# A change to a kernel

A Trainium2 kernel in Tile for eight cores. Each change is traced through the code before it is run; then its result is given, and at the end why.

## The inputs

From the reference program:

~~~python
kernel_name = 'mk_xattn_ffn_d1_seqx_r4_3297f5'
~~~

The reference program's inputs, by name, type and shape, before any split over the cores:

~~~text
x: bfloat16 [32, 256, 256]
ctx_1024: bfloat16 [32, 77, 256]
L0_xattn_Wq: bfloat16 [256, 256]
L0_xattn_bq: bfloat16 [256]
L0_xattn_Wk: bfloat16 [256, 256]
L0_xattn_bk: bfloat16 [256]
L0_xattn_Wv: bfloat16 [256, 256]
L0_xattn_bv: bfloat16 [256]
L0_xattn_Wo: bfloat16 [256, 256]
L0_xattn_bo: bfloat16 [256]
L0_ffn_w1_w: bfloat16 [1024, 256]
L0_ffn_w1_s: bfloat16 [1024]
L0_ffn_w2_w: bfloat16 [1024, 256]
L0_ffn_w2_s: bfloat16 [1024]
L0_ffn_h1_w: bfloat16 [1024, 1024]
L0_ffn_h1_s: bfloat16 [1024]
L0_ffn_h2_w: bfloat16 [1024, 1024]
L0_ffn_h2_s: bfloat16 [1024]
L0_ffn_w3_w: bfloat16 [256, 1024]
L0_ffn_w3_s: bfloat16 [256]
~~~

## The kernel

This version passes the check below.

~~~python
from concourse import mybir
import concourse.bass as bass
AF = mybir.ActivationFunctionType
ALU = mybir.AluOpType
BF = mybir.dt.bfloat16
F32 = mybir.dt.float32
I32 = mybir.dt.int32
AX = mybir.AxisListType
ALL = ("core_a", "core_b", "hbm")
P = 128
NB = 4
TK = 77
H = 8
NEG = -1.0e30
EPS = 1e-5
SCALE = 32.0 ** -0.5
def input_shard_spec():
    return {
        "x": (ALL, None, None),
        "ctx_1024": (ALL, None, None),
        "L0_ffn_w1_w": (ALL, None),
        "L0_ffn_w1_s": (ALL,),
        "L0_ffn_w2_w": (ALL, None),
        "L0_ffn_w2_s": (ALL,),
        "L0_ffn_h1_w": (ALL, None),
        "L0_ffn_h1_s": (ALL,),
        "L0_ffn_h2_w": (ALL, None),
        "L0_ffn_h2_s": (ALL,),
        "L0_ffn_w3_w": (None, ALL),
    }
def _merge(main, side, ratio):
    acc = 0.0
    for _ in main:
        acc += ratio
        while acc >= 1.0 and side is not None:
            acc -= 1.0
            if next(side, "end") == "end":
                side = None
    if side is not None:
        for _ in side:
            pass
def _chain(*gs):
    for g in gs:
        yield from g
def _zip(*gs):
    gs = list(gs)
    while gs:
        for g in list(gs):
            if next(g, "end") == "end":
                gs.remove(g)
            else:
                yield
def _run(g, n=None):
    while n is None or n > 0:
        if next(g, "end") == "end":
            return
        if n is not None:
            n -= 1
def kernel(tc, ins, outs):
    nc = tc.nc
    out = outs[0]
    x_in = ins["x"]
    ctx_in = ins["ctx_1024"]
    NT = 2 * NB
    with (
        tc.sbuf_pool(name="const", bufs=1) as cp,
        tc.sbuf_pool(name="work", bufs=2) as wp,
        tc.psum_pool(name="psf", bufs=4) as psf,
        tc.psum_pool(name="pss", bufs=2) as pss,
        tc.psum_pool(name="pst", bufs=2) as pst,
    ):
        ENG = mybir.EngineType
        order = tc.manual_schedule(engines={ENG.PE, ENG.Activation, ENG.DVE, ENG.Pool})
        order.__enter__()
        nc.scalar.preload_act_table_set("natural_log_exp_and_others")
        xs = cp.tile([P, NB, 2, 256], BF, name="xs")
        cx = cp.tile([TK, NB, 256], BF, name="cx")
        wn = {n: cp.tile([P, 2, 256], BF, name="n_" + n) for n in ("Wq", "Wk", "Wv", "Wo")}
        bias = cp.tile([P, 2, 2], BF, name="bias")
        bo = cp.tile([P, 256], BF, name="bo")
        bv = cp.tile([TK, 256], BF, name="bv")
        sc = cp.tile([P, 6], BF, name="sc")
        wnat = cp.tile([P, 2560], BF, name="wnat")
        w3nat = cp.tile([P, 2, P], BF, name="w3nat")
        offs = {"w1": (0, 256), "w2": (256, 256), "h1": (512, 1024), "h2": (1536, 1024)}
        ident = cp.tile([P, P], BF, name="ident")
        nc.vector.memset(ident[:], 1.0)
        nc.gpsimd.affine_select(out=ident[:], in_=ident[:], pattern=[[-1, P]], compare_op=ALU.is_equal,
                                fill=0.0, base=0, channel_multiplier=1)
        def ldw(e, n):
            e.dma_start(out=wn[n][:], in_=ins["L0_xattn_" + n].rearrange("(t p) d -> p t d", p=P))
        def ldf(e, n):
            o, w = offs[n]
            e.dma_start(out=wnat[:, o:o + w], in_=ins[f"L0_ffn_{n}_w"][:])
        def lds(e, n):
            i = list(offs).index(n)
            e.dma_start(out=sc[:, i:i + 1], in_=ins[f"L0_ffn_{n}_s"].rearrange("(p o) -> p o", o=1))
        nc.sync.dma_start(out=xs[:, 0], in_=x_in[0].rearrange("(t p) d -> p t d", p=P))
        ldw(nc.scalar, "Wk")
        nc.sync.dma_start(out=cx[:], in_=ctx_in.rearrange("b k d -> k b d"))
        ldw(nc.scalar, "Wq")
        ldf(nc.sync, "w1")
        ldf(nc.sync, "w2")
        lds(nc.sync, "w1")
        lds(nc.sync, "w2")
        ldf(nc.sync, "h1")
        ldw(nc.sync, "Wv")
        ldw(nc.sync, "Wo")
        ldf(nc.sync, "h2")
        nc.sync.dma_start(out=w3nat[:], in_=ins["L0_ffn_w3_w"].rearrange("(t p) i -> p t i", p=P))
        nc.sync.dma_start(out=xs[:, 1:NB], in_=x_in[1:NB].rearrange("b (t p) d -> p b t d", p=P))
        for i, n in enumerate(("bk", "bq")):
            nc.gpsimd.dma_start(out=bias[:, i], in_=ins["L0_xattn_" + n].rearrange("(t p) -> p t", p=P))
        lds(nc.gpsimd, "h1")
        lds(nc.gpsimd, "h2")
        w12a = cp.tile([P, 8, 4, P], BF, name="w12a")
        h1a = cp.tile([P, 8, 8, P], BF, name="h1a")
        h2a = cp.tile([P, 8, 8, P], BF, name="h2a")
        w3a = cp.tile([P, 8, 256], BF, name="w3a")
        oall = cp.tile([P, NT, 8, 256], BF, name="oall")
        groups = [list(range(8))]
        NSEND = 6
        coll_cm = tc.collective(replica_groups=groups, shared_outs=[w12a[:], h1a[:], h2a[:], w3a[:], oall[:]],
                                sems=4 + NSEND)
        coll = coll_cm.__enter__()
        kflat = cp.tile([P, NB, 8 * TK], BF, name="kblk")
        kblk = kflat[:].rearrange("p b (m j k) -> p b m j k", m=2, j=4)
        nc.vector.memset(kflat[:, 0].bitcast(I32), 0)
        mask = cp.tile([P, 4, TK], BF, name="mask")
        nc.vector.memset(mask[:], 0.0)
        vext = cp.tile([TK, NB, H, 33], BF, name="vext")
        nc.vector.memset(vext[:, :, :, 32:33], 1.0)
        epst = cp.tile([P, 1], F32, name="epst")
        nc.vector.memset(epst[:], EPS)
        biasf = cp.tile([P, 2, 2], F32, name="biasf")
        nc.vector.memset(kflat[:, 1:NB].bitcast(I32), 0)
        def ln_rstd(srcs, act):
            return ln_fin(ln_stats(srcs), len(srcs), act)
        def behind(inst, first):
            tc.add_manual_dep(inst.ins, first.ins.name,
                              mybir.DependencyInfo(mybir.DependencyClass.NoSync, mybir.DependencyReason.DATA),
                              reason="engine order")
        def ln_stats(srcs, after=None):
            n = len(srcs)
            st = wp.tile([P, n, 6], F32, name=f"st{n}", bufs=4)
            mv = wp.tile([P, n, 2], F32, name=f"mv{n}", bufs=4)
            for i, s_ in enumerate(srcs):
                bi = nc.vector.bn_stats(out=st[:, i], in_=s_)
                if after is not None:
                    behind(bi, after)
                nc.vector.bn_aggr(out=mv[:, i], in_=st[:, i])
            return mv
        def ln_fin(mv, n, act):
            y = wp.tile([P, n], I32, name=f"y{n}", bufs=4)
            yf = y[:].bitcast(F32)
            a = wp.tile([P, n], F32, name=f"a{n}", bufs=4)[:]
            if act:
                nc.scalar.activation(out=a, in_=mv[:, :, 1], func=AF.Ln, bias=epst[:])
                nc.scalar.activation(out=yf, in_=a, func=AF.Exp, scale=-0.5)
            else:
                e = nc.gpsimd
                v = wp.tile([P, n], F32, name=f"v{n}", bufs=4)[:]
                e.tensor_scalar(out=v, in0=mv[:, :, 1], scalar1=EPS, scalar2=None, op0=ALU.add)
                e.tensor_scalar(out=y[:], in0=v.bitcast(I32), scalar1=-0.5, scalar2=1597463007.0,
                                op0=ALU.mult, op1=ALU.add)
                for _ in range(2):
                    e.tensor_tensor(out=a, in0=yf, in1=yf, op=ALU.mult)
                    e.tensor_tensor(out=a, in0=a, in1=v, op=ALU.mult)
                    e.tensor_scalar(out=a, in0=a, scalar1=-0.5, scalar2=1.5, op0=ALU.mult, op1=ALU.add)
                    e.tensor_tensor(out=yf, in0=a, in1=yf, op=ALU.mult)
            return mv, yf
        def ln_apply(dst, src, mvy, i):
            mv, yf = mvy
            return nc.vector.tensor_scalar(out=dst, in0=src, scalar1=mv[:, i, 0:1], scalar2=yf[:, i:i + 1],
                                    op0=ALU.subtract, op1=ALU.mult)
        def evac(e, dst, src):
            if e is nc.scalar:
                nc.scalar.copy(out=dst, in_=src)
            else:
                return nc.vector.tensor_copy(out=dst, in_=src)
        def transp2(dst, src, eng):
            ps = pst.tile([P, 2, P], BF, name="pT", tag="t")
            for k in range(2):
                nc.tensor.transpose(ps[:, k], src[:, k * P:(k + 1) * P], ident[:])
            return evac(eng, dst, ps[:])
        wT = {n: cp.tile([P, 2, 256], BF, name="t_" + n) for n in wn}
        wt_ps = {}
        def wtrans(n, ev=True):
            ps = psf.tile([P, 2, 256], BF, name="pWT", tag="f")
            for t in range(2):
                for k in range(2):
                    nc.tensor.transpose(ps[:, k, t * P:(t + 1) * P], wn[n][:, t, k * P:(k + 1) * P], ident[:])
            wt_ps[n] = ps
            if ev:
                wt_evac(n)
        def wt_evac(n):
            nc.scalar.copy(out=wT[n][:], in_=wt_ps[n][:])
        cT = cp.tile([P, 2, NB, TK], BF, name="cT")
        def ctx_T(b0, n, eng):
            pc = psf.tile([P, 2, NB, 80], BF, name="pc", tag="f")
            for i in range(n):
                for k in range(2):
                    nc.tensor.transpose(pc[:, k, i, 0:TK], cx[:, b0 + i, k * P:(k + 1) * P], ident[0:TK, 0:TK])
            evac(eng, cT[:, :, b0:b0 + n], pc[:, :, 0:n, 0:TK])
        def kproj(b0, n, m, eng):
            pk = psf.tile([P, NB, TK], F32, name="pk", tag="f")
            for k in range(2):
                nc.tensor.matmul(pk[:, 0:n], wT["Wk"][:, k, m * P:(m + 1) * P], cT[:, k, b0:b0 + n],
                                 start=k == 0, stop=k == 1)
            for j in range(4):
                r = slice(32 * j, 32 * j + 32)
                if eng is nc.scalar:
                    nc.scalar.activation(out=kblk[r, b0:b0 + n, m, j, :], in_=pk[r, 0:n], func=AF.Identity,
                                         bias=biasf[r, 0, m:m + 1])
                else:
                    nc.vector.tensor_scalar(out=kblk[r, b0:b0 + n, m, j, :], in0=pk[r, 0:n],
                                            scalar1=biasf[r, 0, m:m + 1], scalar2=None, op0=ALU.add)
        def vproj(b):
            pv = psf.tile([TK, 256], F32, name="pv", tag="f")
            for k in range(2):
                nc.tensor.matmul(pv[:], cT[:, k, b], wT["Wv"][:, k], start=k == 0, stop=k == 1)
            nc.vector.tensor_tensor(
                out=vext[:, b, :, 0:32], in0=pv[:].rearrange("p (h d) -> p h d", d=32),
                in1=bv[:].rearrange("p (h d) -> p h d", d=32), op=ALU.add)
        xb = cp.tile([P, NT, 256], F32, name="xb")
        x1s, xT1s = {}, {}
        def resid(e, ts, after=None):
            for t in ts:
                i = e.tensor_tensor(out=xb[:, t], in0=xs[:, t // 2, t % 2], in1=bo[:], op=ALU.add)
                if after is not None:
                    behind(i, after)
        def s_xhat(st, t, mvy, i):
            st["xh"] = wp.tile([P, 256], BF, name="xh", bufs=3)
            ln_apply(st["xh"][:], xs[:, t // 2, t % 2], mvy, i)
        def s_xT(st, t):
            st["xT"] = wp.tile([P, 2, P], BF, name="xT", bufs=3)
            transp2(st["xT"][:], st["xh"], nc.vector)
        def s_q(st, t):
            pq = pst.tile([P, 2, P], F32, name="pq", tag="t")
            for m in range(2):
                for k in range(2):
                    nc.tensor.matmul(pq[:, m], wT["Wq"][:, k, m * P:(m + 1) * P], st["xT"][:, k],
                                     start=k == 0, stop=k == 1)
            st["qT"] = wp.tile([P, 2, P], BF, name="qT", bufs=3)
            nc.vector.tensor_tensor(out=st["qT"][:], in0=pq[:],
                                    in1=biasf[:, 1].unsqueeze(2).to_broadcast([P, 2, P]), op=ALU.add)
        def s_S(st, t, m):
            b = t // 2
            if m == 0:
                st["Sm"] = wp.tile([P, H, TK], BF, name="Sm", bufs=3)
                st["Pm"] = wp.tile([P, H, TK], BF, name="Pm", bufs=3)
            S = pss.tile([P, 4, TK], F32, name="S")
            hs = slice(4 * m, 4 * m + 4)
            pe_mask = t == 0
            if pe_mask:
                nc.tensor.matmul(S[:], ident[:], mask[:], start=True, stop=False)
            nc.tensor.matmul(S[:], st["qT"][:, m], kflat[:, b, 4 * TK * m:4 * TK * (m + 1)], start=not pe_mask, stop=True)
            if t % 2 == 0 and not pe_mask:
                nc.vector.tensor_tensor(out=S[:], in0=S[:], in1=mask[:], op=ALU.add)
            st["S", m] = S
        def s_mx(st, m):
            st["mx", m] = wp.tile([P, 4, 1], F32, name="mx", bufs=4)
            nc.vector.tensor_reduce(out=st["mx", m][:, :, 0], in_=st["S", m][:], axis=AX.X, op=ALU.max)
        def s_sub(st, m):
            nc.vector.tensor_tensor(out=st["Sm"][:, 4 * m:4 * m + 4], in0=st["S", m][:],
                                    in1=st["mx", m][:].to_broadcast([P, 4, TK]), op=ALU.subtract)
        def s_exp(st, h0, h1):
            nc.scalar.activation(out=st["Pm"][:, h0:h1], in_=st["Sm"][:, h0:h1], func=AF.Exp, scale=SCALE)
        def s_PT(st, t, m, eng=None):
            if m == 0:
                st["PT"] = wp.tile([TK, H, P], BF, name="PT", bufs=3)
            hs = slice(4 * m, 4 * m + 4)
            pP = pst.tile([TK, 4, P], BF, name="pP", tag="t")
            for h in range(4):
                nc.tensor.transpose(pP[:, h], st["Pm"][:, 4 * m + h], ident[:])
            evac(eng or (nc.vector if m else nc.scalar), st["PT"][:, hs], pP[:])
        def s_PV(st, t):
            s_PV1(st, t)
            s_PV2(st)
        def s_PV1(st, t):
            pO = pst.tile([P, H, 33], F32, name="pO", tag="t")
            for h in range(H):
                nc.tensor.matmul(pO[:, h], st["PT"][:, h], vext[:, t // 2, h], start=True, stop=True)
            st["pO"] = pO
        def s_PV2(st):
            pO = st["pO"]
            rz = wp.tile([P, H, 1], F32, name="rz", bufs=3)
            nc.vector.reciprocal(out=rz[:], in_=pO[:, :, 32:33])
            st["O"] = wp.tile([P, H, 32], BF, name="O", bufs=3)
            nc.vector.tensor_tensor(out=st["O"][:], in0=pO[:, :, 0:32], in1=rz[:].to_broadcast([P, H, 32]), op=ALU.mult)
        def s_OT(st, t):
            st["OT"] = wp.tile([P, 2, P], BF, name="OT", bufs=3)
            transp2(st["OT"][:], st["O"][:].rearrange("p h d -> p (h d)"), nc.scalar)
        def s_Wo(st, t):
            py = pst.tile([P, 256], F32, name="py", tag="t")
            for k in range(2):
                nc.tensor.matmul(py[:], st["OT"][:, k], wT["Wo"][:, k], start=k == 0, stop=k == 1)
            st["py"] = py
        def s_x1(st, t):
            x1s[t] = wp.tile([P, 256], F32, name="x1", bufs=6)
            nc.vector.tensor_tensor(out=x1s[t][:], in0=st["py"][:], in1=xb[:, t], op=ALU.add)
        def s_x1hat(st, t, mvy, i):
            st["xh1"] = wp.tile([P, 256], BF, name="xh1", bufs=3)
            return ln_apply(st["xh1"][:], x1s[t][:], mvy, i)
        def ln_in(ts):
            return ln_fin(ln_stats([xs[:, t // 2, t % 2] for t in ts]), len(ts), False)
        sts = [{} for _ in range(NT)]
        def pre_ln(ts):
            mvy = ln_in(ts)
            yield
            yield
            yield
            for i, t in enumerate(ts):
                s_xhat(sts[t], t, mvy, i)
                yield
        def pre_q(ts):
            for f in (s_xT, s_q):
                for t in ts:
                    f(sts[t], t)
                    yield
        def att2(ts, dsts, fill):
            both = [(sts[t], t) for t in ts]
            for m in range(2):
                for st, t in both:
                    s_S(st, t, m)
                    s_mx(st, m)
                    s_sub(st, m)
                    yield
            yield
            for st, t in both:
                s_exp(st, 0, H)
            yield
            for m in range(2):
                for st, t in both:
                    s_PT(st, t, m)
                    yield
            for f in (s_PV, s_OT):
                for st, t in both:
                    f(st, t)
                    yield
            for st, t in both:
                s_Wo(st, t)
                s_x1(st, t)
                yield
            mvy2 = ln_rstd([x1s[t][:] for t in ts], False)
            yield
            yield from fill
            for i, (st, t) in enumerate(both):
                s_x1hat(st, t, mvy2, i)
            yield
            for (st, t), d in zip(both, dsts):
                transp2(d, st["xh1"], nc.vector)
                yield
        cur = {}
        def f_in(ts, n_fill=0):
            N = len(ts) * P
            G = 512 // N
            xT1 = xT1s[ts]
            hT = wp.tile([P, 8, N], BF, name="hT", tag="hg", bufs=6)
            cur[ts] = hT
            for mp in range(8 // G):
                p1 = psf.tile([P, G, N], F32, name="p1", tag="f")
                p2 = psf.tile([P, G, N], F32, name="p2", tag="f")
                for pp, w0 in ((p1, 0), (p2, 2)):
                    for i in range(G):
                        for k in range(2):
                            nc.tensor.matmul(pp[:, i], w12a[:, G * mp + i, w0 + k], xT1[:, k], start=k == 0, stop=k == 1)
                    if w0 == 0:
                        th = wp.tile([P, G, N], BF, name="th", tag="th", bufs=3)
                        nc.scalar.activation(out=th[:], in_=p1[:], func=AF.Tanh, scale=0.5)
                        yield
                u = wp.tile([P, G, N], F32, name="u", tag="u", bufs=3)
                nc.vector.scalar_tensor_tensor(out=u[:], in0=th[:], scalar=1.0, in1=p1[:], op0=ALU.add, op1=ALU.mult)
                nc.vector.tensor_tensor(out=hT[:, G * mp:G * mp + G], in0=u[:], in1=p2[:], op=ALU.mult)
                yield
            if n_fill > 0:
                yield
        def f_hid(ts, wa):
            N = len(ts) * P
            G = 512 // N
            src = cur[ts]
            g = wp.tile([P, 8, N], BF, name="g", tag="hg", bufs=6)
            for mp in range(8 // G):
                p1 = psf.tile([P, G, N], F32, name="p1", tag="f")
                for i in range(G):
                    for k in range(8):
                        nc.tensor.matmul(p1[:, i], wa[:, G * mp + i, k], src[:, k], start=k == 0, stop=k == 7)
                        if (i * 8 + k + 1) * N % 1024 == 0 and (i, k) != (G - 1, 7):
                            yield
                nc.scalar.activation(out=g[:, G * mp:G * mp + G], in_=p1[:], func=AF.Gelu)
                yield
            cur[ts] = g
        sem_i = [4]
        ov = out.rearrange("(r q) t d -> r q t d", r=8).rearrange("r q (t p) d -> (q t) p r d", p=P)
        def f_out(ts):
            n = len(ts)
            ob = wp.tile([P, n, 256], BF, name=f"ob{n}")
            p3 = psf.tile([P, 2, 256], F32, name="p3", tag="f")
            src = cur[ts]
            for i, t in enumerate(ts):
                for k in range(8):
                    nc.tensor.matmul(p3[:, i], src[:, k, i * P:(i + 1) * P], w3a[:, k], start=k == 0, stop=k == 7)
                nc.vector.tensor_tensor(out=ob[:, i], in0=p3[:, i], in1=x1s[t][:], op=ALU.add)
                yield
            recv = coll.sems[sem_i[0]]
            sem_i[0] += 1
            dst = oall[:, ts[0]:ts[0] + n]
            inc = coll.remote_dma_broadcast_einops(dst, ob[:], remote_sem=recv, repeat="R p t f -> S p t R f")
            coll.wait_inc(recv, inc, acquire=[dst])
            for t in ts:
                nc.sync.dma_start(out=ov[t], in_=oall[:, t])
        diag = cp.tile([P, 6, P], BF, name="diag")
        mine = []
        def mk_diag(e, i, n, f=None):
            e.tensor_tensor(out=diag[:, i:i + n], in0=ident[:].unsqueeze(1).to_broadcast([P, n, P]),
                            in1=sc[:, i:i + n].unsqueeze(2).to_broadcast([P, n, P]), op=ALU.mult)
        def shard_T(i, o, nblk, mt, m0, eng):
            ps = psf.tile([P, nblk, P], F32, name="pw", tag="f")
            for k in range(nblk):
                s_ = wnat[:, o + k * P:o + (k + 1) * P] if i < 4 else w3nat[:, k]
                d_ = i + k if i == 4 else (i + k // 2 if i == 0 else i)
                nc.tensor.matmul(ps[:, k], s_, diag[:, d_], start=True, stop=True)
            if eng is None:
                nc.scalar.copy(out=mt[:, 0:2], in_=ps[:, 0:2])
                nc.scalar.mul(out=mt[:, 2:4], in_=ps[:, 2:4], mul=0.5)
            else:
                evac(eng, mt[:, m0:m0 + nblk], ps[:])
        mt12 = cp.tile([P, 4, P], BF, name="mine12")
        mth1 = cp.tile([P, 8, P], BF, name="mineh1")
        mth2 = cp.tile([P, 8, P], BF, name="mineh2")
        mt3 = cp.tile([P, 2, P], BF, name="mine3")
        def send(pi, dst, mt):
            if pi < 3:
                inc = coll.remote_dma_broadcast_einops(dst[:], mt[:], remote_sem=coll.sems[pi], repeat="R p k f -> S p R k f")
            else:
                inc = coll.remote_dma_broadcast_einops(dst[:], mt[:].rearrange("p k f -> p (k f)"),
                                                       remote_sem=coll.sems[pi], repeat="R p f -> S p R f")
            mine.append((pi, inc, dst))
        def xT1_for(ts):
            tl = wp.tile([P, 2, len(ts) * P], BF, name=f"xT1_{len(ts)}", bufs=4)
            xT1s[ts] = tl
            return [tl[:, :, i * P:(i + 1) * P] for i in range(len(ts))]
        (d1,) = xT1_for((1,))
        (d0,) = xT1_for((0,))
        A, B = {}, {}
        mvA = ln_stats([xs[:, 0, 1]])
        mvB = ln_stats([xs[:, 0, 0]])
        wtrans("Wk", False)
        ctx_T(0, 1, nc.vector)
        yA = ln_fin(mvA, 1, True)
        yB = ln_fin(mvB, 1, True)
        wt_evac("Wk")
        s_xhat(A, 1, yA, 0)
        s_xhat(B, 0, yB, 0)
        nc.vector.tensor_copy(out=biasf[:, 0], in_=bias[:, 0])
        wtrans("Wq")
        s_xT(A, 1)
        mk_diag(nc.gpsimd, 0, 2)
        mk_diag(nc.gpsimd, 2, 1)
        kproj(0, 1, 0, nc.vector)
        kproj(0, 1, 1, nc.scalar)
        nc.vector.tensor_copy(out=biasf[:, 1], in_=bias[:, 1])
        nc.gpsimd.affine_select(out=mask[:], in_=mask[:], pattern=[[0, 4], [-1, TK]], compare_op=ALU.is_ge,
                                fill=NEG, base=0, channel_multiplier=1)
        nc.gpsimd.dma_start(out=bv[:], in_=ins["L0_xattn_bv"][:].partition_broadcast(TK))
        s_q(A, 1)
        s_xT(B, 0)
        shard_T(0, 0, 4, mt12, 0, None)
        send(0, w12a, mt12)
        nc.gpsimd.dma_start(out=bo[:], in_=ins["L0_xattn_bo"][:].partition_broadcast(P))
        nc.gpsimd.dma_start(out=sc[:, 4:6], in_=ins["L0_ffn_w3_s"].rearrange("(t p) -> p t", p=P))
        mk_diag(nc.gpsimd, 3, 1)
        resid(nc.gpsimd, (1, 0))
        s_S(A, 1, 0)
        s_S(A, 1, 1)
        s_mx(A, 0)
        s_mx(A, 1)
        s_sub(A, 0)
        s_sub(A, 1)
        wtrans("Wv")
        s_exp(A, 0, 4)
        s_exp(A, 4, 8)
        s_q(B, 0)
        vproj(0)
        s_PT(A, 1, 0)
        s_PT(A, 1, 1)
        mv23 = ln_stats([xs[:, 1, 0], xs[:, 1, 1]])
        wtrans("Wo")
        shard_T(2, 512, 4, mth1, 0, nc.scalar)
        s_PV(A, 1)
        shard_T(2, 1024, 4, mth1, 4, nc.scalar)
        send(1, h1a, mth1)
        mk_diag(nc.gpsimd, 4, 2)
        s_S(B, 0, 0)
        s_OT(A, 1)
        y23 = ln_fin(mv23, 2, True)
        s_xhat(sts[2], 2, y23, 0)
        s_mx(B, 0)
        s_S(B, 0, 1)
        s_sub(B, 0)
        s_Wo(A, 1)
        s_x1(A, 1)
        mvA = ln_stats([x1s[1][:]])
        s_mx(B, 1)
        s_exp(B, 0, 4)
        yA = ln_fin(mvA, 1, True)
        s_sub(B, 1)
        s_x1hat(A, 1, yA, 0)
        s_xhat(sts[3], 3, y23, 1)
        s_exp(B, 4, 8)
        nc.scalar.preload_act_table_set("gelu_and_others")
        shard_T(3, 1536, 4, mth2, 0, nc.scalar)
        gate = transp2(d1, A["xh1"], nc.vector)
        s_PT(B, 0, 0, nc.vector)
        s_PT(B, 0, 1, nc.vector)
        shard_T(3, 2048, 4, mth2, 4, nc.scalar)
        send(2, h2a, mth2)
        shard_T(4, 0, 2, mt3, 0, nc.scalar)
        send(3, w3a, mt3)
        for pi, inc, dst in mine:
            coll.wait_inc(coll.sems[pi], inc, acquire=[dst[:]])
        resid(nc.gpsimd, range(2, 4))
        f1 = f_in((1,))
        s_PV(B, 0)
        _run(f1, 2)
        s_OT(B, 0)
        _run(f1, 1)
        s_Wo(B, 0)
        _run(f1, 1)
        s_x1(B, 0)
        yB = ln_rstd([x1s[0][:]], False)
        resid(nc.gpsimd, range(4, NT))
        pq = pre_q((2, 3))
        ctx_T(1, 3, nc.scalar)
        _run(pq, 1)
        kproj(1, 3, 0, nc.scalar)
        vproj(1)
        f1 = f_hid((1,), h1a)
        _run(f1, 1)
        _run(pq, 1)
        _run(f1, 1)
        kproj(1, 3, 1, nc.vector)
        _run(f1, 1)
        s_x1hat(B, 0, yB, 0)
        _run(f1, 1)
        _run(pq, 1)
        _run(f1, 2)
        transp2(d0, B["xh1"], nc.vector)
        _run(pq, 1)
        _run(f1)
        def v23():
            vproj(2)
            yield
            vproj(3)
            yield
        d = xT1_for((2, 3))
        _merge(_chain(f_in((0,), 1), f_hid((1,), h2a), f_hid((0,), h1a), f_hid((0,), h2a),
                      f_out((1,)), f_out((0,))), _chain(att2((2, 3), d, v23()), pre_ln((4, 5))), 1.0)
        d = xT1_for((4, 5))
        _merge(_chain(f_in((2, 3), 1), f_hid((2, 3), h1a), f_hid((2, 3), h2a), f_out((2, 3))),
               _chain(pre_q((4, 5)), att2((4, 5), d, pre_ln((6, 7)))), 0.85)
        d = xT1_for((6,)) + xT1_for((7,))
        _merge(_chain(f_in((4, 5), 1), f_hid((4, 5), h1a), f_hid((4, 5), h2a), f_out((4, 5))),
               _chain(pre_q((6, 7)), att2((6, 7), d, iter((0, 0, 0)))), 0.75)
        _run(_chain(f_in((6,)), f_hid((6,), h1a), f_in((7,)), f_hid((6,), h2a), f_hid((7,), h1a), f_out((6,)),
                    f_hid((7,), h2a), f_out((7,))))
        order.__exit__(None, None, None)
        coll_cm.__exit__(None, None, None)
~~~

## The check

Each version is built for the chip and then run in the instruction-level simulator with its race detector on. The run must end, and the outputs must be finite and agree with the reference within bounds. A version can fail by a data race, a semaphore race, a deadlock, NaN or inf, wrong values, a read of memory that it has not written, or a refusal by the build. The simulator fills memory that was never written with NaN and refuses most reads of bytes that still belong to an earlier tile. Tile gives a tile its slot at its first write; tiles of one tag take their slots in the order in which the code first writes them, while other ready work may be reordered; a deadlock over slots is found when the kernel is built.

## Change 1, to the kernel above

~~~diff
--- before.py
+++ after.py
@@ -305,54 +305,8 @@
         def ln_in(ts):
             return ln_fin(ln_stats([xs[:, t // 2, t % 2] for t in ts]), len(ts), False)
         sts = [{} for _ in range(NT)]
-        def pre_ln(ts):
-            mvy = ln_in(ts)
-            yield
-            yield
-            yield
-            for i, t in enumerate(ts):
-                s_xhat(sts[t], t, mvy, i)
-                yield
-        def pre_q(ts):
-            for f in (s_xT, s_q):
-                for t in ts:
-                    f(sts[t], t)
-                    yield
-        def att2(ts, dsts, fill):
-            both = [(sts[t], t) for t in ts]
-            for m in range(2):
-                for st, t in both:
-                    s_S(st, t, m)
-                    s_mx(st, m)
-                    s_sub(st, m)
-                    yield
-            yield
-            for st, t in both:
-                s_exp(st, 0, H)
-            yield
-            for m in range(2):
-                for st, t in both:
-                    s_PT(st, t, m)
-                    yield
-            for f in (s_PV, s_OT):
-                for st, t in both:
-                    f(st, t)
-                    yield
-            for st, t in both:
-                s_Wo(st, t)
-                s_x1(st, t)
-                yield
-            mvy2 = ln_rstd([x1s[t][:] for t in ts], False)
-            yield
-            yield from fill
-            for i, (st, t) in enumerate(both):
-                s_x1hat(st, t, mvy2, i)
-            yield
-            for (st, t), d in zip(both, dsts):
-                transp2(d, st["xh1"], nc.vector)
-                yield
         cur = {}
-        def f_in(ts, n_fill=0):
+        def f_in(ts, by_tanh=False):
             N = len(ts) * P
             G = 512 // N
             xT1 = xT1s[ts]
@@ -361,19 +315,26 @@
             for mp in range(8 // G):
                 p1 = psf.tile([P, G, N], F32, name="p1", tag="f")
                 p2 = psf.tile([P, G, N], F32, name="p2", tag="f")
+                th = wp.tile([P, G, N], BF, name="th", tag="th", bufs=3)
+                cuts = [(0, G)] if mp < 8 // G - 1 else [(0, G // 2), (G // 2, G)]
                 for pp, w0 in ((p1, 0), (p2, 2)):
                     for i in range(G):
                         for k in range(2):
                             nc.tensor.matmul(pp[:, i], w12a[:, G * mp + i, w0 + k], xT1[:, k], start=k == 0, stop=k == 1)
                     if w0 == 0:
-                        th = wp.tile([P, G, N], BF, name="th", tag="th", bufs=3)
-                        nc.scalar.activation(out=th[:], in_=p1[:], func=AF.Tanh, scale=0.5)
+                        for c0, c1 in cuts:
+                            nc.scalar.activation(out=th[:, c0:c1], in_=p1[:, c0:c1], func=AF.Tanh if by_tanh else AF.Silu,
+                                                 scale=0.5 if by_tanh else 1.0)
                         yield
-                u = wp.tile([P, G, N], F32, name="u", tag="u", bufs=3)
-                nc.vector.scalar_tensor_tensor(out=u[:], in0=th[:], scalar=1.0, in1=p1[:], op0=ALU.add, op1=ALU.mult)
-                nc.vector.tensor_tensor(out=hT[:, G * mp:G * mp + G], in0=u[:], in1=p2[:], op=ALU.mult)
-                yield
-            if n_fill > 0:
+                if by_tanh:
+                    u = wp.tile([P, G, N], F32, name="u", tag="u", bufs=2)
+                    nc.vector.scalar_tensor_tensor(out=u[:], in0=th[:], scalar=1.0, in1=p1[:], op0=ALU.add, op1=ALU.mult)
+                    nc.vector.scalar_tensor_tensor(out=hT[:, G * mp:G * mp + G], in0=u[:], scalar=0.5, in1=p2[:],
+                                                   op0=ALU.mult, op1=ALU.mult)
+                else:
+                    for c0, c1 in cuts:
+                        nc.vector.tensor_tensor(out=hT[:, G * mp + c0:G * mp + c1], in0=th[:, c0:c1], in1=p2[:, c0:c1],
+                                                op=ALU.mult)
                 yield
         def f_hid(ts, wa):
             N = len(ts) * P
@@ -420,11 +381,7 @@
                 s_ = wnat[:, o + k * P:o + (k + 1) * P] if i < 4 else w3nat[:, k]
                 d_ = i + k if i == 4 else (i + k // 2 if i == 0 else i)
                 nc.tensor.matmul(ps[:, k], s_, diag[:, d_], start=True, stop=True)
-            if eng is None:
-                nc.scalar.copy(out=mt[:, 0:2], in_=ps[:, 0:2])
-                nc.scalar.mul(out=mt[:, 2:4], in_=ps[:, 2:4], mul=0.5)
-            else:
-                evac(eng, mt[:, m0:m0 + nblk], ps[:])
+            evac(eng, mt[:, m0:m0 + nblk], ps[:])
         mt12 = cp.tile([P, 4, P], BF, name="mine12")
         mth1 = cp.tile([P, 8, P], BF, name="mineh1")
         mth2 = cp.tile([P, 8, P], BF, name="mineh2")
@@ -465,7 +422,7 @@
         nc.gpsimd.dma_start(out=bv[:], in_=ins["L0_xattn_bv"][:].partition_broadcast(TK))
         s_q(A, 1)
         s_xT(B, 0)
-        shard_T(0, 0, 4, mt12, 0, None)
+        shard_T(0, 0, 4, mt12, 0, nc.scalar)
         send(0, w12a, mt12)
         nc.gpsimd.dma_start(out=bo[:], in_=ins["L0_xattn_bo"][:].partition_broadcast(P))
         nc.gpsimd.dma_start(out=sc[:, 4:6], in_=ins["L0_ffn_w3_s"].rearrange("(t p) -> p t", p=P))
@@ -484,7 +441,6 @@
         vproj(0)
         s_PT(A, 1, 0)
         s_PT(A, 1, 1)
-        mv23 = ln_stats([xs[:, 1, 0], xs[:, 1, 1]])
         wtrans("Wo")
         shard_T(2, 512, 4, mth1, 0, nc.scalar)
         s_PV(A, 1)
@@ -493,8 +449,6 @@
         mk_diag(nc.gpsimd, 4, 2)
         s_S(B, 0, 0)
         s_OT(A, 1)
-        y23 = ln_fin(mv23, 2, True)
-        s_xhat(sts[2], 2, y23, 0)
         s_mx(B, 0)
         s_S(B, 0, 1)
         s_sub(B, 0)
@@ -506,63 +460,113 @@
         yA = ln_fin(mvA, 1, True)
         s_sub(B, 1)
         s_x1hat(A, 1, yA, 0)
-        s_xhat(sts[3], 3, y23, 1)
+        mv23 = ln_stats([xs[:, 1, 0], xs[:, 1, 1]])
         s_exp(B, 4, 8)
-        nc.scalar.preload_act_table_set("gelu_and_others")
-        shard_T(3, 1536, 4, mth2, 0, nc.scalar)
-        gate = transp2(d1, A["xh1"], nc.vector)
+        transp2(d1, A["xh1"], nc.vector)
+        y23 = ln_fin(mv23, 2, True)
+        nc.scalar.preload_act_table_set("silu_and_others")
         s_PT(B, 0, 0, nc.vector)
         s_PT(B, 0, 1, nc.vector)
-        shard_T(3, 2048, 4, mth2, 4, nc.scalar)
+        f1 = f_in((1,))
+        _run(f1, 1)
+        shard_T(3, 1536, 4, mth2, 0, nc.scalar)
+        s_PV(B, 0)
+        _run(f1, 1)
+        shard_T(3, 2048, 4, mth2, 4, nc.vector)
         send(2, h2a, mth2)
-        shard_T(4, 0, 2, mt3, 0, nc.scalar)
-        send(3, w3a, mt3)
-        for pi, inc, dst in mine:
-            coll.wait_inc(coll.sems[pi], inc, acquire=[dst[:]])
-        resid(nc.gpsimd, range(2, 4))
-        f1 = f_in((1,))
-        s_PV(B, 0)
-        _run(f1, 2)
         s_OT(B, 0)
         _run(f1, 1)
         s_Wo(B, 0)
+        shard_T(4, 0, 2, mt3, 0, nc.scalar)
+        send(3, w3a, mt3)
         _run(f1, 1)
+        for pi, inc, dst in mine:
+            coll.wait_inc(coll.sems[pi], inc, acquire=[dst[:]])
         s_x1(B, 0)
         yB = ln_rstd([x1s[0][:]], False)
-        resid(nc.gpsimd, range(4, NT))
-        pq = pre_q((2, 3))
+        resid(nc.gpsimd, range(2, NT))
+        for i in range(2):
+            s_xhat(sts[2 + i], 2 + i, y23, i)
         ctx_T(1, 3, nc.scalar)
-        _run(pq, 1)
+        s_xT(sts[2], 2)
         kproj(1, 3, 0, nc.scalar)
+        s_xT(sts[3], 3)
         vproj(1)
         f1 = f_hid((1,), h1a)
-        _run(f1, 1)
-        _run(pq, 1)
-        _run(f1, 1)
+        _run(f1, 2)
         kproj(1, 3, 1, nc.vector)
+        s_q(sts[2], 2)
         _run(f1, 1)
         s_x1hat(B, 0, yB, 0)
         _run(f1, 1)
-        _run(pq, 1)
+        s_q(sts[3], 3)
         _run(f1, 2)
         transp2(d0, B["xh1"], nc.vector)
-        _run(pq, 1)
         _run(f1)
-        def v23():
-            vproj(2)
-            yield
-            vproj(3)
-            yield
+        def place(main, items):
+            items = sorted(items, key=lambda it: it[0])
+            n = 0
+            for _ in main:
+                while items and items[0][0] <= n:
+                    items.pop(0)[1]()
+                n += 1
+            for _, f in items:
+                f()
+        def on(f, *a):
+            return lambda: f(*a)
+        kept = {}
+        def it_ln1(ts, n0, n1):
+            def a():
+                kept[ts] = ln_in(ts)
+            def b():
+                for i, t in enumerate(ts):
+                    s_xhat(sts[t], t, kept[ts], i)
+            return [(n0, a), (n1, b)]
+        def it_q(ts, n):
+            c, d = ts
+            return [(n, on(s_xT, sts[c], c)), (n + 1, on(s_xT, sts[d], d)),
+                    (n + 3, on(s_q, sts[c], c)), (n + 4, on(s_q, sts[d], d))]
+        def it_S(ts, ns):
+            def f(t, m):
+                s_S(sts[t], t, m)
+                s_mx(sts[t], m)
+                s_sub(sts[t], m)
+            return [(n, on(f, t, m)) for n, (m, t) in zip(ns, [(m, t) for m in range(2) for t in ts])]
+        def it_rest(ts, ds, n_exp, n_pt, n_pv, n_ot, n_wo, n_hat):
+            a, b = ts
+            def ex():
+                for t in ts:
+                    s_exp(sts[t], 0, H)
+            def wo(t):
+                s_Wo(sts[t], t)
+                s_x1(sts[t], t)
+            def nrm():
+                kept[ts, 1] = ln_rstd([x1s[t][:] for t in ts], False)
+            def hat():
+                for i, t in enumerate(ts):
+                    s_x1hat(sts[t], t, kept[ts, 1], i)
+            r = [(n_exp, ex)]
+            r += [(n_pt + i, on(s_PT, sts[t], t, m)) for i, (m, t) in enumerate([(m, t) for m in range(2) for t in ts])]
+            for n, f in ((n_pv, s_PV), (n_ot, s_OT)):
+                r += [(n, on(f, sts[a], a)), (n + 1, on(f, sts[b], b))]
+            r += [(n_wo, on(wo, a)), (n_wo + 1, on(wo, b)), (n_wo + 2, nrm), (n_hat, hat)]
+            r += [(n_hat + 1 + i, on(transp_x1, ds[i], sts[t])) for i, t in enumerate(ts)]
+            return r
+        def transp_x1(dst, st):
+            return transp2(dst, st["xh1"], nc.vector)
         d = xT1_for((2, 3))
-        _merge(_chain(f_in((0,), 1), f_hid((1,), h2a), f_hid((0,), h1a), f_hid((0,), h2a),
-                      f_out((1,)), f_out((0,))), _chain(att2((2, 3), d, v23()), pre_ln((4, 5))), 1.0)
+        place(_chain(f_in((0,), True), f_hid((1,), h2a), f_hid((0,), h1a), f_hid((0,), h2a), f_out((1,)), f_out((0,))),
+              it_S((2, 3), (1, 2, 4, 6)) + it_rest((2, 3), d, 8, 12, 17, 19, 21, 27)
+              + it_ln1((4, 5), 10, 18) + [(14, on(vproj, 2)), (16, on(vproj, 3))] + it_q((4, 5), 22)
+              + it_S((4, 5), (28, 29, 29, 29))[:2])
         d = xT1_for((4, 5))
-        _merge(_chain(f_in((2, 3), 1), f_hid((2, 3), h1a), f_hid((2, 3), h2a), f_out((2, 3))),
-               _chain(pre_q((4, 5)), att2((4, 5), d, pre_ln((6, 7)))), 0.85)
+        place(_chain(f_in((2, 3)), f_hid((2, 3), h1a), f_hid((2, 3), h2a), f_out((2, 3))),
+              it_S((4, 5), (0, 0, 1, 3))[2:] + it_rest((4, 5), d, 7, 11, 17, 20, 23, 30)
+              + it_ln1((6, 7), 14, 21) + it_q((6, 7), 26) + it_S((6, 7), (34, 36, 38, 40)))
         d = xT1_for((6,)) + xT1_for((7,))
-        _merge(_chain(f_in((4, 5), 1), f_hid((4, 5), h1a), f_hid((4, 5), h2a), f_out((4, 5))),
-               _chain(pre_q((6, 7)), att2((6, 7), d, iter((0, 0, 0)))), 0.75)
-        _run(_chain(f_in((6,)), f_hid((6,), h1a), f_in((7,)), f_hid((6,), h2a), f_hid((7,), h1a), f_out((6,)),
+        place(_chain(f_in((4, 5)), f_hid((4, 5), h1a), f_hid((4, 5), h2a), f_out((4, 5))),
+              it_rest((6, 7), d, 7, 11, 17, 20, 23, 30))
+        _run(_chain(f_in((6,)), f_in((7,)), f_hid((6,), h1a), f_hid((6,), h2a), f_hid((7,), h1a), f_out((6,)),
                     f_hid((7,), h2a), f_out((7,))))
         order.__exit__(None, None, None)
         coll_cm.__exit__(None, None, None)
~~~

### Trace

1. Hunks in order.
 - The generators `pre_ln`, `pre_q` and `att2` go.
 - `f_in` takes `by_tanh`. `th` (tag `th`, 3 bufs) is written in `cuts`, `u` drops to 2 bufs, and Silu replaces Tanh by default.
 - `shard_T` loses its `eng is None` branch, so w1 and w2 shards are both evacuated unscaled.
 - The LN stages of tiles 2 and 3 move later (`mv23`, `y23`, tags `st2`, `mv2`, `y2`, `xh`).
 - The table preload names `silu_and_others` and moves.
 - `f1 = f_in((1,))` and four `_run(f1, 1)` now stand before the `coll.wait_inc` loop over `mine` (semaphores 0 to 3; `w12a`, `h1a`, `h2a`, `w3a`).
 - `place` with item lists replaces `_merge`, and the last chain puts `f_in((7,))` before the hidden layers.

2. Scale factors in `f_in`. Formerly w2 carried 0.5 from `nc.scalar.mul(..., mul=0.5)`, and h = (tanh(p1/2)+1)·p1·(0.5·p2), which is silu(p1)·p2. Now `mt12` is unscaled. The tanh path multiplies by `scalar=0.5` in the second `scalar_tensor_tensor`, and the other path is `Silu` with scale 1.0 times p2. Both give silu(p1)·p2, so the values agree.

3. Operand legality and cuts. For N=128, G=4 and mp runs over 0, 1: cuts are `[(0,4)]`, then `[(0,2),(2,4)]`. For N=256, G=2 and mp runs over 0..3, the last having `[(0,1),(1,2)]`. All of `th` is covered each time. The vector product takes `th` from SBUF and `p2` from PSUM, so there is only one PSUM tensor. The second `scalar_tensor_tensor` has `u` in SBUF and `p2` in PSUM. Each p tile is 2 KiB, one bank. ACT reads p1 while PE writes p2 in another bank. These are legal.

4. Who writes `w12a` before its first read? The only writers are the broadcasts: `send(0, w12a, mt12)` issues `remote_dma_broadcast_einops(dst[:], mt[:], remote_sem=coll.sems[0], ...)` on each of eight cores and appends `(pi, inc, dst)` to `mine`. `send` contains no wait. The bytes are taken over by `coll.wait_inc(coll.sems[pi], inc, acquire=[dst[:]])`.

5. `f_in((1,))` by hand.
 - Trip mp=0: `_run(f1, 1)` issues eight matmuls with `w12a[:, 0..3, 0..1]` as stationary operand, then Silu, and stops at the first yield. The next `_run` reads `w12a[:, 0..3, 2..3]` and forms `hT[:, 0:4]`.
 - Trip mp=1: the third run reads `w12a[:, 4..7, 0..1]`, the fourth `w12a[:, 4..7, 2..3]`.
 - Only after this fourth run does the code reach `for pi, inc, dst in mine:`. All 32 matmuls, reading all 8 × 4 blocks, are therefore traced ahead of the acquire.

6. Does anything else order them? PE keeps program order, and its earlier work concerns attention and local shards. `d1` orders the moving operand `xT1` only. `shard_T(0, ...)` and its ACT copy order the source `mt12`, not arrivals from seven peers. Even if the local send were tracked as a write of `dst`, its local completion says nothing about another core's write. The Trainium skill, under "DMA: Bandwidth & Descriptors", says only the full completion count shows that data has landed and that a later access must wait for it. No such wait precedes these reads. An acquire placed after them does not order these reads. The remote writes into `w12a` and the PE reads of the same bytes stay unordered.

7. Which face does this show? Send 0 is issued well before: after it PE and the other engines go through A's scores, exp, PV, Wo and LN, and B's scores. The shards have probably arrived by then, so finite data is likely while the order is absent. If they had not, the read would meet NaN fill. A race detector compares ordering, not luck, so the first report is likelier a race.

8. The other shards: `h1a` is first read by `f_hid((1,), h1a)` after the loop, `h2a` in the first `place`, and `w3a` in `f_out`. All are after the acquires. Only `w12a` is exposed.

9. Semaphores: `sems=4 + NSEND` is ten. `f_out` is called for (1,), (0,), (2,3), (4,5), (6,), (7,), six calls using 4..9. Counts match.

10. `place` order.
 - First call: scores of 2, 3 at 1, 2, 4, 6; exp at 8; PT 12..15; V projections 14 and 16 before PV at 17; OT 19, Wo 21, norm 23, hat 27, transposes 28, 29. LN for (4,5) at 10 and 18; q at 22, 23, 25, 26; the first two scores of (4,5) at 28, 29, after q. Leftovers are flushed in sorted order.
 - Second call: remaining scores at 1 and 3, exp 7, LN (6,7) at 14 and 21, q 26..30, scores 34..40.
 - Last call: exp 7 onward. Each producer precedes its consumer.

11. Slots. Each `S` is followed by max and subtract before the pair of `pss` slots is reused. `pq`, `pT`, `pO`, `py` are evacuated within their item. `x1` has six slots for tiles 1, 0, 2, 3, 4, 5; tiles 6, 7 reuse those of 1 and 0, whose readers `f_out((1,))` and `f_out((0,))` were traced in the first `place`. `xh` with 3 bufs holds pairs consumed before the next pair. `f_in` holds p1 and p2, with at most one `pw` between, under four `psf` slots. No cycle appears.

12. `Gelu` after the Silu preload: the ScalarE page of the Trainium skill says the back end places a load before an activation whose set is absent, so this costs time at most.

13. Weighing: the single fault is the unwaited read of `w12a`, present on every schedule. It should be met as a race between remote writes and PE reads. A report as an unwritten read is the next candidate, NaN after that. Slots, values and semaphores give no earlier failure.

Verdict before the run: it fails with a data race (chance of passing: 7 in 100).

### Result

The version failed with a data race.

~~~text
concourse.bass_interp.WorkerRaceCondition: Worker process crashed during simulation: 1 (exit code 1), 3 (exit code 1), 5 (exit code 1), 7 (exit code 1), 8 (exit code 1)
Worker 1 raised bass_rust.RaceCondition: Multi-core race on w12a_145: prior op issued by core 0, current op issued by core 0 (detected on core 0)
READ(w12a_145) without proper synchronization with prior op WRITE(w12a_145) that updates collective_0_88 to 8, but this READ only waited on collective_0_88 >= 0.
Prior Instruction I-257 :  PL RemoteDMABroadcastHostgenTriggerAnt wait:S[monotonic_255]>=R[Pool_monotonic_255_cnt] out=[dt.bfloat16@w12a_145_set:[[4096, 128], [1, 4096]]] in=[dt.bfloat16@mine12_170_set:[[512, 128], [1, 512]]] contiguous_bytes=1024 remote_sem=101 remote_sem_name=collective_0_88 local_sem_update=SyncUpdate(sync_type='semaphore', id=132, ant_name='DMAHOSTGEN1_88', update_mode='sem-add-imm', update_value=16, update_reg=None) src_stride_d=0 src_stride_i=262144 src_stride_j=0 dst_stride_s=1024 dst_stride_i=262144 dst_stride_j=0 dim_i=128 dim_j=1 dst_shared=False cce=0 cce_dtype=0 re [cut]
Current Instruction I-2764 :  PE Ldweights wait:S[DMAHOSTGEN0_88]>=16 in=[dt.bfloat16@w12a_145_set:[[4096, 128], [1, 128]]] tile_size=(128, 128) tile_position=(0, 0)  layer=timed_kernel
Prior Instruction Traceback:
File "kernel.py", line 426, in kernel
send(0, w12a, mt12)
File "kernel.py", line 391, in send
inc = coll.remote_dma_broadcast_einops(dst[:], mt[:], remote_sem=coll.sems[pi], repeat="R p k f -> S p R k f")
~~~

## Trying a fix

Step 5 found it: the message's PE `Ldweights` reads `w12a_145` after waiting only for `collective_0_88 >= 0` against the write from `send(0, w12a, mt12)`. A repair must declare send 0's acquire before `f1 = f_in((1,))`; the other three shards are acquired before their readers.

~~~diff
--- before.py
+++ after.py
@@ -468,4 +468,6 @@
         s_PT(B, 0, 0, nc.vector)
         s_PT(B, 0, 1, nc.vector)
+        for pi, inc, dst in mine[:1]:
+            coll.wait_inc(coll.sems[pi], inc, acquire=[dst[:]])
         f1 = f_in((1,))
         _run(f1, 1)
@@ -481,5 +483,5 @@
         send(3, w3a, mt3)
         _run(f1, 1)
-        for pi, inc, dst in mine:
+        for pi, inc, dst in mine[1:]:
             coll.wait_inc(coll.sems[pi], inc, acquire=[dst[:]])
         s_x1(B, 0)
~~~

The first `Ldweights` of `w12a` now waits for the full count of send 0, and each semaphore is still declared once. PE may stand at that wait before the shards of sends 2 and 3 are transposed, but every core issues send 0 earlier and without needing `w12a`, so no cycle forms. What remains is a fault in the reordered items, such as a wrong value, that the race hid; the counts give none. Chance of passing: 88 in 100.

The patched version passed the check.

The pass confirms that declaring send 0's acquire ahead of the reads closes the race; the patched version was not run on a chip. The patch cures the fault and keeps the early `f_in`. It gives up PE work behind the wait, such as `shard_T(3, ...)`, overlapping a late arrival. The try's "before `f1 = f_in((1,))`" is too strict: that line only makes a generator, so the place between it and the first `_run(f1, 1)` would also serve.

## Why change 1 failed

The rule of the acquire decides the case: by default `coll.wait_inc` executes nothing, and of this core's accesses of the buffers in `acquire=` only the later ones wait for the count. Before the change, the loop over all of `mine` stood ahead of `f1 = f_in((1,))`, so every read of `w12a` came after its acquire.

A chip would be exposed too. The printed instruction has no wait for the peers' shards, so with a late peer the product takes whatever bytes `w12a` held before. Whether a peer is ever that late was not run.

The trace in hindsight. The verdict before the run was right, and by the true cause. Steps 4 to 6 decided it and hold. Step 5's count stands: two trips of 16 matmuls give 32, all traced before the acquire, with four yields for four `_run(f1, 1)`. The result settles step 7's doubt whether the report would be a race or NaN. That step's "The shards have probably arrived by then" is a guess about timing which the message does not test. The pass of the patched version fits steps 2, 3 and 8 to 12 in the simulator, and no second fault appeared behind the race.

To carry over. When a change moves compute ahead of a declaring `wait_inc(..., acquire=[...])`, check that each buffer filled by peers is acquired before its first traced read, since the acquire binds only later accesses.
